# A change to a kernel

A Trainium2 kernel in raw Bass. Each change is traced through the code before it is run; then its result is given, and at the end why.

## The inputs

The reference program's inputs, by name, type and shape:

~~~text
dense_ctx: float32 [2048, 16]
ids: int32 [2048, 39]
tbl_0: float32 [1000, 16]
tbl_1: float32 [125000, 16]
tbl_2: float32 [1250, 16]
tbl_3: float32 [12500, 16]
tbl_4: float32 [125000, 16]
tbl_5: float32 [1000, 16]
tbl_6: float32 [1000, 16]
tbl_7: float32 [125000, 16]
tbl_8: float32 [1250, 16]
tbl_9: float32 [1250, 16]
tbl_10: float32 [125000, 16]
tbl_11: float32 [125000, 16]
tbl_12: float32 [1000, 16]
tbl_13: float32 [12500, 16]
tbl_14: float32 [1250, 16]
tbl_15: float32 [12500, 16]
tbl_16: float32 [1000, 16]
tbl_17: float32 [1000, 16]
tbl_18: float32 [125000, 16]
tbl_19: float32 [1000, 16]
tbl_20: float32 [125000, 16]
tbl_21: float32 [1250, 16]
tbl_22: float32 [12500, 16]
tbl_23: float32 [1250, 16]
tbl_24: float32 [125000, 16]
tbl_25: float32 [1000, 16]
tbl_26: float32 [12500, 16]
tbl_27: float32 [12500, 16]
tbl_28: float32 [1000, 16]
tbl_29: float32 [12500, 16]
tbl_30: float32 [12500, 16]
tbl_31: float32 [1000, 16]
tbl_32: float32 [125000, 16]
tbl_33: float32 [125000, 16]
tbl_34: float32 [1000, 16]
tbl_35: float32 [12500, 16]
tbl_36: float32 [12500, 16]
tbl_37: float32 [12500, 16]
tbl_38: float32 [1000, 16]
W_top1: float32 [272, 512]
b_top1: float32 [512]
W_top2: float32 [512, 256]
b_top2: float32 [256]
W_top3: float32 [256, 1]
L0_rec_w0: float32 [39, 39, 128]
L0_rec_w1: float32 [39, 64, 128]
L0_rec_w2: float32 [39, 64, 128]
L0_rec_b0: float32 [128]
L0_rec_b1: float32 [128]
L0_rec_b2: float32 [128]
~~~

## The kernel

This version passes the check below. Parts that the changes do not touch are left out, as marked.

~~~python
import numpy as np
import concourse.bass as bass
from concourse import mybir
from concourse.alu_op_type import AluOpType as ALU
from contextlib import ExitStack
BATCH, FIELDS, DIM = 2048, 39, 16
MAPS = 128
HALF = MAPS // 2
ROWS = 128
GROUPS = BATCH // ROWS
CHAN = DIM // 2
COLS = ROWS * CHAN
BANK = 512
CHUNKS = 2 * GROUPS
SHIFTS = FIELDS // 2 + 1
PER0 = 3
N0 = -(-SHIFTS // PER0)
N1 = -(-FIELDS // 2)
TILES = N1 + N0 + N1
TRIPLE = FIELDS * PER0
PERIODS = 2
FLAT = FIELDS * DIM
TURNED = -(-FLAT // 128)
PIECE = 2
PIECES = N1 // PIECE
RING0 = 4
D1, D2, D3, DENSE = 272, 512, 256, 16
CTX = 64 + DENSE
PAIRED = range(0, N1)
SQUARED = range(N1, N1 + N0)
LAST = range(N1 + N0, TILES)
PLAN = "PFPFPFPFDPFDPFDPFDVV" "FFFFFFF" "PFPFPFPFDPFDPFDPFDFV"
SPLIT, ON_DVE = "VDP", "VD"
NP, NH = 8, 5
LATE = 2
LZ = 4
SUB, SUB_D = 3, 2
KEEP_AT = 30
SUM01_AT, SUM2_AT = N1 + LZ + 2, N1 + 1
TURN_AT, COPY_AT, WRITE_AT, GATHER_AT = 13, 15, 16, 20
FIRST_PIECES = 2
OFFSET, AFTER = 3, 12
def layer_of(j):
    return 1 if j in PAIRED else 0 if j in SQUARED else 2
def rows_of(j):
    if j in SQUARED:
        u = j - N1
        return FIELDS * min(PER0, SHIFTS - PER0 * u)
    t = j if j in PAIRED else j - N1 - N0
    return HALF * min(2, FIELDS - 2 * t)
def stacked(j):
    return PLAN[j] == "V" and rows_of(j) == HALF
def rank(j, kinds):
    return sum(PLAN[i] in kinds for i in range(j))
def slot(j, kinds, ring):
    short = -rank(TILES, kinds) % ring
    whole = rank(TILES, kinds) - short * (ring - 1)
    assert whole >= 0
    r = rank(j, kinds)
    return r % ring if r < whole else (r - whole) % (ring - 1)
def pairs():
    firsts, taken = [], set()
    for j in [*PAIRED[:-2], *LAST[:-2]]:
        if j not in taken and "D" not in PLAN[j:j + 2] and slot(j + 1, PLAN, NP) == slot(j, PLAN, NP) + 1:
            firsts.append(j)
            taken |= {j, j + 1}
    return firsts
def earlier(j, kinds, ring):
    for back, upto in ((0, j), (1, TILES)):
        for i in reversed(range(upto)):
            if PLAN[i] in kinds and slot(i, kinds, ring) == slot(j, kinds, ring):
                return back, i
def gather_slots():
    free = [p for p in range(GATHER_AT + 1, 2 * TILES) if PLAN[p % TILES] != "P"]
    among = [p for p in free if p % TILES in SQUARED]
    rest = [p for p in free if p % TILES not in SQUARED]
    need = FIELDS - len(among)
    return sorted(among + [rest[i * len(rest) // need] for i in range(need)])
GATHERS = gather_slots()
DOUBLED = pairs()
FIRST_D = [next((j for j in of if PLAN[j] == "D"), None) for of in (PAIRED, LAST)]
assert all(PLAN[j] != "D" or j + SUB_D <= of[-1] for of in (PAIRED, LAST) for j in of)
class Turn:
    def __init__(self, loop, plus):
        self.loop, self.plus = loop, plus
        self.fixed, self.odd = loop is None, plus % 2
    def shift(self, n):
        return Turn(self.loop, self.plus + n)
    def number(self):
        return self.plus
    def real(self):
        return not self.fixed or 0 <= self.plus < CHUNKS
    def count(self, per, plus):
        return self.linear(2 * per, per * self.plus + plus)
    def group(self, per, plus):
        return self.linear(per, per * (self.plus // 2) + plus)
    def linear(self, per, plus):
        return plus if self.fixed else self.loop * per + plus
def turns(engine, emit, loops=GROUPS - 1):
    for j in range(TILES):
        emit(Turn(None, -1), j)
    for p in range(2 * TILES + OFFSET):
        emit(Turn(None, p // TILES), p % TILES)
    with engine.Fori(1, loops) as g:
        for p in range(OFFSET, OFFSET + 2 * TILES):
            emit(Turn(g, p // TILES), p % TILES)
    for p in range(2 * loops * TILES + OFFSET, CHUNKS * TILES + AFTER):
        emit(Turn(None, p // TILES), p % TILES)
def build(nc, a, out):
    f32, f32r, i32 = mybir.dt.float32, mybir.dt.float32r, mybir.dt.int32
    ACT, AX = mybir.ActivationFunctionType, mybir.AxisListType
    ALL = "FVDP"
    plan_f = PLAN.count("F")
    plan_r = TILES - plan_f
    x_periods = nc.dram_tensor("x_periods", (GROUPS, PERIODS, FLAT, ROWS), f32, kind="Internal").ap()
    kept = nc.dram_tensor("features", (GROUPS, 128, 2 * ROWS), f32, kind="Internal").ap()
    ctx = ExitStack()
    with ctx:
        def sb(name, shape, dt=f32):
            return ctx.enter_context(nc.sbuf_tensor(name, shape, dt))
        def ps(name, banks):
            return ctx.enter_context(nc.psum_tensor(name, [128, banks * BANK], f32))
        def sem(name):
            return ctx.enter_context(nc.semaphore(name))
        with nc.sbuf_tensor("spread_r", [128, N1, COLS], f32r) as spread_r:
# ... lines 126 to 130 left out
        ident = sb("ident", [128, 128])
        bias = sb("bias", [128, 3])
        mark = sb("mark", [128, 2])
        mark_dve = sb("mark_dve", [128, 2])
        rows_id = sb("rows_id", [ROWS, FIELDS], i32)
        all_ids = sb("all_ids", [ROWS, GROUPS, FIELDS], i32)
        landed = sb("landed", [ROWS, FIELDS, DIM])
# ... lines 138 to 144 left out
        with nc.sbuf_tensor("low", [128, NP, COLS], f32r) as low:
# ... lines 146 to 148 left out
        zacc = [ps("zacc_a", 2), ps("zacc_b", 2)]
        maps1, maps2 = ps("maps1", 2), ps("maps2", 2)
# ... lines 151 to 153 left out
        s_wload = sem("s_wload")
        s_zero = sem("s_zero")
        s_prep = sem("s_prep")
        s_fold = sem("s_fold")
        s_cast = sem("s_cast")
        s_first = sem("s_first")
        s_all = sem("s_all")
        s_ids = sem("s_ids")
        s_mark = sem("s_mark")
        s_gather = sem("s_gather")
        s_turned = sem("s_turned")
        s_x = sem("s_x")
        s_written = sem("s_written")
# ... lines 167 to 197 left out
        def n_kind(turn, j, kinds):
            at_start = sum(PLAN[i] in kinds for i in SQUARED)
            if turn.fixed and turn.number() < 0:
                return rank(j, kinds) - rank(N1, kinds)
            if turn.fixed and turn.number() == CHUNKS - 1 and j in LAST:
                return turn.count(rank(TILES, kinds), rank(j, kinds))
            return turn.count(rank(TILES, kinds), at_start + rank(j, kinds))
        def low_done(turn, j):
            if PLAN[j] == "P":
                return s_lowp, n_kind(turn, j, "P") + 1
            return s_lowv, n_kind(turn, j, ON_DVE) + 1
        def made(turn, j):
            if PLAN[j] == "D":
                return zacc[(turn.odd + 1) % 2]
            return prod[:, slot(j, ALL, NP), :]
        def n_tile(turn, j, plus=0):
            if turn.fixed and turn.number() < 0:
                return j - N1 + plus
            missing = N0 - LATE if turn.fixed and turn.number() == CHUNKS - 1 and j in LAST else 0
            return turn.count(TILES, N0 + LATE + j - missing + plus)
        def n_late(turn, j):
            return n_tile(turn, j, LATE)
        def tail(of):
            split = [j for j in of if PLAN[j] in SPLIT]
            return split[-1] if split and split[-1] + LATE >= of[-1] else None
        def n_whole(turn, of):
            end = tail(of)
            extra = 1 + (0 if end is None else end + LATE - of[-1])
            return n_tile(turn, of[-1], extra)
        def step_back(turn, j, n):
            for _ in range(n):
                j -= 1
                if j < 0:
                    turn, j = turn.shift(-1), TILES - 1
                    if turn.fixed and turn.number() < 0:
                        return None
                if not has(turn, j):
                    return None
            return turn, j
        def n_prod(turn, j):
            return turn.count(2 * N1, j if j in PAIRED else j - N0)
        def n_square(turn, j):
            return turn.shift(1).count(N0, j - N1)
        def has(turn, j):
            if j in SQUARED:
                return turn.shift(1).real()
            return turn.real()
        def before(turn, j, kinds, ring):
            back, i = earlier(j, kinds, ring)
            then = turn.shift(-back) if back else turn
            if then.fixed and not has(then, i):
                return before(then, i, kinds, ring) if then.number() >= 0 or i in LAST else None
            return then, i
        staged = spread[:, :, :].rearrange("p t c -> p (t c)")
        st0a = staged[:, 0:N0 * MAPS].rearrange("p (t s) -> p t s", s=MAPS)
        st0b = staged[:, N0 * MAPS:2 * N0 * MAPS].rearrange("p (t s) -> p t s", s=MAPS)
        st1 = staged[:, 2 * N0 * MAPS:(2 * N0 + N1) * MAPS].rearrange("p (t s) -> p t s", s=MAPS)
        st2 = staged[:, (2 * N0 + N1) * MAPS:(2 * N0 + 2 * N1) * MAPS].rearrange("p (t s) -> p t s", s=MAPS)
        at = [0]
        staged_r = spread_r[:, :, :].rearrange("p t c -> p (t c)")
        def mlp(parts, n):
            at[0] += n
            assert at[0] <= N1 * COLS
            return staged[0:parts, at[0] - n:at[0]], staged_r[0:parts, at[0] - n:at[0]]
        def cut(views, shape):
            return [v.rearrange("p (t n) -> p t n", t=shape) for v in views]
# ... lines 264 to 278 left out
        def mlp_bank(k):
            return zacc[k % 4 // 2][:, k % 2 * BANK:(k % 2 + 1) * BANK]
        w0, w1, w2 = a["L0_rec_w0"], a["L0_rec_w1"], a["L0_rec_w2"]
        PER = BANK // ROWS
        FULL = N1 - 1
        block = ctx.enter_context(nc.Block())
        def staged_tile(j):
            rows = rows_of(j)
            return (st1[0:rows, j, :] if j in PAIRED else st0a[0:rows, j - N1, :] if j in SQUARED
                    else st2[0:rows, j - N1 - N0, :])
        def weight_home(j):
            r = rank(j, SPLIT)
            return [*zacc, maps1, maps2][r // 8][:, r % 8 * MAPS:(r % 8 + 1) * MAPS]
        def w0_run(start, n):
            return w0.rearrange("h k s -> (h k) s")[start:start + (n - 1) * (FIELDS + 1) + 1:FIELDS + 1, :]
        @block.sync
        def _(sp):
            ids = a["ids"]
            sp.dma_start(rows_id[:, :], ids[0:ROWS, :]).then_inc(s_first, 16)
            sp.dma_start(all_ids[:, :, :], ids.rearrange("(g p) f -> p g f", p=ROWS)).then_inc(s_all, 16)
            sp.dma_start(ident[:, :], a["ident"]).then_inc(s_const, 16)
            for n, b in enumerate(("L0_rec_b0", "L0_rec_b1", "L0_rec_b2")):
                sp.dma_start(bias[:, n:n + 1], a[b].rearrange("(p o) -> p o", o=1)).then_inc(s_const, 16)
            for w, st in ((w1, st1), (w2, st2)):
                flat = w.rearrange("h k s -> (h k) s")
                sp.dma_start(st[:, 0:FULL, :], flat[0:FULL * 128, :].rearrange("(t p) s -> p t s", p=128)
                             ).then_inc(s_wload12, 16)
                sp.dma_start(st[0:HALF, FULL, :], flat[FULL * 128:, :]).then_inc(s_wload12, 16)
            for u, s, lo, hi in W0_RUNS:
                f, g = (lo - s) % FIELDS, (lo + PER0 * u) % FIELDS
                sp.dma_start(st0a[s * FIELDS + lo:s * FIELDS + hi, u, :], w0_run(f * FIELDS + g, hi - lo)
                             ).then_inc(s_wload, 16)
            whole = (TURNED - 1) * 128
            def group_of(n):
                return n.group(1, 0)
            def write_x(n):
                sp.wait_ge(s_x, n.group(1, 1))
                for k in range(PERIODS):
                    to = x_periods[bass.ds(group_of(n), 1), k, :, :]
                    sp.dma_start(to[:, 0:whole, :].rearrange("g (q p) b -> (g p) q b", p=128), x[:, 0:TURNED - 1, :]
                                 ).then_inc(s_written, 16)
                    sp.dma_start(to[:, whole:FLAT, :].rearrange("g p b -> (g p) b"), x[0:FLAT - whole, TURNED - 1, :]
                                 ).then_inc(s_written, 16)
            def period(n, first, rows):
                flat = x_periods[bass.ds(group_of(n), 1), :, :, :].rearrange("g k (f d) b -> (g k f) (d b)", d=DIM)
                return flat[first:first + rows, n.odd * COLS:(n.odd + 1) * COLS]
            def load_shifted(n, u):
                for s in range(rows_of(N1 + u) // FIELDS):
                    sp.dma_start(shifted[s * FIELDS:(s + 1) * FIELDS, u % RING0, :], period(n, PER0 * u, FIELDS)
                                 ).then_inc(s_shifted[u], 16)
            def load_first(n):
                sp.wait_ge(s_written, n.group(32 * PERIODS, 32 * PERIODS))
                for s in range(PER0):
                    sp.dma_start(x_thrice[s * FIELDS:(s + 1) * FIELDS, :], period(n, FIELDS - s, FIELDS)
                                 ).then_inc(s_thrice, 16)
                for u in range(RING0):
                    load_shifted(n, u)
            def load_spread(n, q):
                for h in range(2):
                    first = h * FIELDS + 2 * PIECE * q + h
                    tiles = len(range(2 * PIECE * q + h, min(FIELDS, 2 * PIECE * (q + 1)), 2))
                    src = period(n, first, 2 * tiles - 1)[0:2 * tiles - 1:2, :]
                    sp.dma_start(spread[h * HALF:(h + 1) * HALF, PIECE * q:PIECE * q + tiles, :],
                                 src.unsqueeze(0).to_broadcast([HALF, tiles, COLS])).then_inc(s_spread[q], 16)
            def emit(turn, j):
                nxt, after = turn.shift(1), turn.shift(2)
                if turn.fixed and turn.number() == -1 and j == 0:
                    write_x(nxt)
                    load_first(nxt)
                    sp.wait_ge(s_prep, 1)
                    for q in range(FIRST_PIECES):
                        load_spread(nxt, q)
                if j == WRITE_AT and not turn.odd and after.real():
                    write_x(after)
                u = j - N1 - 1 + RING0
                if RING0 <= u < N0 and nxt.real():
                    sp.wait_ge(s_square, nxt.count(N0, u - RING0 + 1))
                    load_shifted(nxt, u)
                if turn.fixed and turn.number() == -1 and j == SQUARED[-1]:
                    for q in range(FIRST_PIECES, PIECES):
                        load_spread(nxt, q)
                if j == SQUARED[-1] and after.real():
                    sp.wait_ge(s_square, nxt.count(N0, N0))
                    load_first(after)
                q = (j - LAST[0]) // PIECE
                if j in LAST and (j - LAST[0]) % PIECE == PIECE - 1 and turn.real() and nxt.real():
                    sp.wait_ge(s_prod, n_prod(turn, j) + 1)
                    load_spread(nxt, q)
            turns(sp, emit, GROUPS - 2)
            sp.wait_ge(s_prod, 2 * N1 * CHUNKS)
            wt1, wt2 = a["W_top1"], a["W_top2"]
            loads = [
# ... lines 371 to 380 left out
            for dst, src in loads:
                sp.dma_start(dst, src, allow_slow_non_contiguous=True).then_inc(s_mlp, 16)
            for n in range(4):
                sp.wait_ge(s_kept, 16 * PER * (n + 1))
                sp.dma_start(m_feats[:, PER * n:PER * (n + 1), :, :].rearrange("p g w b -> p g (w b)"),
                             kept[PER * n:PER * (n + 1), :, :].rearrange("g p c -> p g c")).then_inc(s_feats[n], 16)
            sp.wait_ge(s_hc, 28)
            sp.dma_start(out.rearrange("b o -> o b"), m_y[0:1, :]).then_inc(s_out, 16)
            sp.wait_ge(s_out, 16)
        @block.gpsimd
        def _(pool):
            tables = [a[f"tbl_{f}"] for f in range(FIELDS)]
            nc.gpsimd.memset(mark[:, :], 0.0).then_inc(s_mark, 1)
            def gather(first, last):
                for f in range(first, last):
                    nc.gpsimd.indirect_dma_start(
                        out=landed[:, f, :], out_offset=None, in_=tables[f],
                        in_offset=bass.IndirectOffsetOnAxis(ap=rows_id[:, f:f + 1], axis=0),
                    ).then_inc(s_gather, 16)
            def touch():
                nc.gpsimd.tensor_tensor(mark[:, 0:1], mark[:, 0:1], mark[:, 1:2], ALU.add).then_inc(s_mark, 1)
            def numbers(n, group):
                pool.wait_ge(s_turned, n.group(1, 0))
                pool.wait_ge(s_mark, n.group(2, -1))
                touch()
                nc.gpsimd.tensor_copy(rows_id[:, :], all_ids[:, bass.ds(group, 1), :].rearrange("p g f -> p (g f)")
                                      ).then_inc(s_ids, 1)
                pool.wait_ge(s_ids, n.group(1, 0))
                pool.wait_ge(s_mark, n.group(2, 0))
                touch()
            def low_part(turn, j):
                rows, at_ = rows_of(j), slot(j, ALL, NP)
                pool.wait_ge(s_round, n_kind(turn, j, SPLIT) + 1)
                nc.gpsimd.tensor_tensor(low[0:rows, at_, :], prod[0:rows, at_, :], high[0:rows, slot(j, SPLIT, NH), :],
                                        ALU.subtract).then_inc(s_lowp, 1)
            def emit(turn, j):
                if turn.fixed and turn.number() == -1 and j == 0:
                    pool.wait_ge(s_first, 16)
                    gather(0, FIELDS)
                    pool.wait_ge(s_all, 16)
                    numbers(turn.shift(3), 1)
                    gather(0, 12)
                if PLAN[j] == "P" and has(turn, j):
                    low_part(turn, j)
                if turn.fixed and turn.number() == -1 and j in SQUARED:
                    gather(12 + 2 * (j - N1), 14 + 2 * (j - N1))
                if turn.fixed and turn.number() == 0 and j < 13:
                    gather(26 + j, 27 + j)
                fetched = turn.shift(3 if turn.odd else 4)
                if fetched.real() and (not turn.fixed or turn.number() >= 0):
                    if j == GATHER_AT and not turn.odd:
                        numbers(fetched, fetched.group(1, 0))
                    if turn.odd * TILES + j in GATHERS:
                        f = GATHERS.index(turn.odd * TILES + j)
                        gather(f, f + 1)
            turns(pool, emit, GROUPS - 2)
        @block.scalar
        def _(act):
            act.wait_ge(s_zero, 1)
            for u, s, lo, hi in W0_RUNS:
                if (u, s) != (0, 0):
                    f, g = (lo - s) % FIELDS, (lo + PER0 * u) % FIELDS
                    act.dma_start(st0b[s * FIELDS + lo:s * FIELDS + hi, u, :], w0_run(g * FIELDS + f, hi - lo)
                                  ).then_inc(s_wload, 16)
            def cast_weights(tiles):
                for j in tiles:
                    rows = rows_of(j)
                    if PLAN[j] == "F":
                        last = nc.scalar.activation(w_plain[0:rows, rank(j, "F"), :], staged_tile(j), ACT.Copy)
                        continue
                    nc.scalar.activation(weight_home(j)[0:rows, :], staged_tile(j), ACT.Copy)
                    if stacked(j):
                        nc.scalar.activation(w_high[HALF:128, rank(j, SPLIT), :], staged_tile(j), ACT.Copy)
                    last = nc.scalar.activation(w_high[0:rows, rank(j, SPLIT), :], staged_tile(j), ACT.Copy)
                last.then_inc(s_cast, 1)
            act.wait_ge(s_wload12, 16 * 4)
            cast_weights([*PAIRED, *LAST])
            act.wait_ge(s_fold, 1)
            cast_weights(SQUARED)
            def take(turn, layer):
                z = zacc[(turn.odd + {1: 0, 0: 1, 2: 0}[layer]) % 2]
                b = bias[:, layer:layer + 1]
                if layer == 2:
                    act.wait_ge(s_mm, n_whole(turn, LAST))
                    if not turn.fixed or turn.number() > 0:
                        act.wait_ge(s_sum2, turn.count(1, 0))
                    nc.scalar.activation(direct2[:, :], z[:, :], ACT.Relu, bias=b).then_inc(s_z2, 1)
                    return
                if layer == 0:
                    act.wait_ge(s_mm, n_whole(turn, SQUARED))
                    if turn.real():
                        act.wait_ge(s_prod, turn.count(2 * N1, N1))
                        act.wait_ge(s_sum01, turn.count(1, 1))
                    to, keep, s = maps1, HALF, s_z0
                else:
                    act.wait_ge(s_mm, n_whole(turn, PAIRED))
                    if not turn.fixed or turn.number() > 0:
                        act.wait_ge(s_prod, turn.count(2 * N1, 0))
                        act.wait_ge(s_sum01, turn.count(1, 0))
                    to, keep, s = maps2, 0, s_z1
                nc.scalar.activation(to[0:HALF, :], z[0:HALF, :], ACT.Relu, bias=b[0:HALF, :])
                nc.scalar.activation(to[HALF:128, :], z[0:HALF, :], ACT.Relu, bias=b[0:HALF, :])
                nc.scalar.activation(direct01[keep:keep + HALF, :], z[HALF:128, :], ACT.Relu,
                                     bias=b[HALF:128, :]).then_inc(s, 1)
            def copy_x(n):
                act.wait_ge(s_turned, n.group(1, 1))
                if not n.fixed or n.number() > 1:
                    act.wait_ge(s_written, n.group(32 * PERIODS, 0))
                whole = (TURNED - 1) * ROWS
                nc.scalar.activation(x[:, 0:TURNED - 1, :].rearrange("p q b -> p (q b)"), maps2[:, 0:whole], ACT.Copy)
                nc.scalar.activation(x[0:FLAT - whole, TURNED - 1, :], maps2[0:FLAT - whole, whole:whole + ROWS], ACT.Copy
                                     ).then_inc(s_x, 1)
            def emit(turn, j):
                nxt, last = turn.shift(1), turn.shift(-1)
                if turn.fixed and turn.number() == -1 and j == 0:
                    copy_x(nxt)
                    act.wait_ge(s_const, 16 * 4)
                if PLAN[j] in SPLIT and has(turn, j):
                    h, rows = slot(j, SPLIT, NH), rows_of(j)
                    if j in SQUARED:
                        act.wait_ge(s_square, n_square(turn, j) + 1)
                    else:
                        act.wait_ge(s_prod, n_prod(turn, j) + 1)
                    was = before(turn, j, SPLIT, NH)
                    if was:
                        act.wait_ge(*low_done(*was))
                        act.wait_ge(s_mm, (n_late if stacked(was[1]) else n_tile)(*was) + 1)
                    nc.scalar.activation(high[0:rows, h, :], made(turn, j)[0:rows, :], ACT.Copy
                                         ).then_inc(s_round, 1)
                if j == COPY_AT and not turn.odd and turn.shift(2).real():
                    copy_x(turn.shift(2))
                if nxt.real() and j == N1 + N0 - 1 + LZ:
                    take(turn, 0)
                if j == N1 - 1 + LZ and turn.real():
                    take(turn, 1)
                if j == LZ - 1 and last.real():
                    take(last, 2)
                if j == KEEP_AT and not turn.odd and turn.shift(-2).real():
                    done = turn.shift(-2)
                    act.wait_ge(s_feat, done.group(2, 2))
                    act.dma_start(kept[bass.ds(done.group(1, 0), 1), :, :].rearrange("g p c -> p (g c)"),
                                  feat[:, :, :].rearrange("p w b -> p (w b)")).then_inc(s_kept, 16)
# ... lines 523 to 533 left out
            def high_features(n):
                act.wait_ge(s_feats[n], 16)
                nc.scalar.activation(m_fh[:, PER * n:PER * (n + 1), :, :], m_feats[:, PER * n:PER * (n + 1), :, :],
                                     ACT.Copy).then_inc(s_fh, 1)
# ... lines 538 to 555 left out
        def _(dve):
            nc.vector.memset(st0b[:, 0, :], 0.0).then_inc(s_zero, 1)
            for j in (PAIRED[-1], LAST[-1]):
                if stacked(j):
                    nc.vector.memset(w_low[HALF:128, rank(j, SPLIT), :].bitcast(f32), 0.0)
            nc.vector.memset(sums[:, :, :, :], 0.0)
            def split_weights(tiles):
                for j in tiles:
                    if PLAN[j] != "F":
                        rows = rows_of(j)
                        nc.vector.tensor_tensor(w_low[0:rows, rank(j, SPLIT), :], weight_home(j)[0:rows, :],
                                                w_high[0:rows, rank(j, SPLIT), :], ALU.subtract)
            dve.wait_ge(s_wload, 16 * N_WLOADS)
            nc.vector.tensor_tensor(st0a[0:TRIPLE, 0:N0 - 1, :], st0a[0:TRIPLE, 0:N0 - 1, :], st0b[0:TRIPLE, 0:N0 - 1, :],
                                    ALU.add)
            fewer = rows_of(N1 + N0 - 1)
            nc.vector.tensor_tensor(st0a[0:fewer, N0 - 1, :], st0a[0:fewer, N0 - 1, :], st0b[0:fewer, N0 - 1, :],
                                    ALU.add).then_inc(s_fold, 1)
            dve.wait_ge(s_cast, 1)
            split_weights([*PAIRED, *LAST])
            dve.wait_ge(s_cast, 2)
            split_weights(SQUARED)
            nc.vector.memset(mark_dve[:, :], 0.0).then_inc(s_prep, 1)
            def low_part(turn, j):
                rows = rows_of(j)
                whole, top = made(turn, j)[0:rows, :], high[0:rows, slot(j, SPLIT, NH), :]
                dve.wait_ge(s_round, n_kind(turn, j, SPLIT) + 1)
                to = high[HALF:128, slot(j, SPLIT, NH), :] if stacked(j) else low[0:rows, slot(j, ALL, NP), :]
                nc.vector.tensor_tensor(to, whole, top, ALU.subtract).then_inc(s_lowv, 1)
            def product(turn, j):
                if j - 1 in DOUBLED:
# ... lines 587 to 590 left out
                for was in held:
                    if stacked(was[1]):
                        dve.wait_ge(*low_done(*was))
                held = [was for was in held if not stacked(was[1])]
                if held:
                    late = {was: 0 if PLAN[was[1]] == "F" else LATE for was in held}
                    was = max(held, key=lambda w: w[0].plus * TILES + w[1] + late[w])
                    dve.wait_ge(s_mm, n_tile(*was, late[was]) + 1)
                if j == FIRST_D[0] and (not turn.fixed or turn.number() > 0):
                    dve.wait_ge(s_z2, turn.count(1, 0))
                if j == FIRST_D[1] and turn.shift(1).real():
                    dve.wait_ge(s_z0, turn.count(1, 2))
# ... lines 603 to 646 left out
            def feature(turn, which):
                dve.wait_ge((s_sum01, s_sum2)[which], turn.count(1, 1))
                if which == 0 and (not turn.fixed or turn.number() > 1):
                    dve.wait_ge(s_kept, turn.group(16, 0))
                nc.vector.tensor_tensor(feat[:, which, :],
                                        sums[:, which, 0, :], sums[:, which, 1, :], ALU.add).then_inc(s_feat, 1)
            def emit(turn, j):
                nxt, last = turn.shift(1), turn.shift(-1)
                if has(turn, j):
                    product(turn, j)
                for kind, behind in (("D", SUB_D), ("V", SUB)):
                    then, i = (turn, j - behind) if j >= behind else (last, j - behind + TILES)
                    if PLAN[i] == kind and has(then, i):
                        low_part(then, i)
                if turn.real() and 0 <= j - SUM01_AT < 3:
                    channel_sum(turn, 0, j - SUM01_AT)
                if turn.real() and turn.odd and j == SUM01_AT + 3:
                    feature(turn, 0)
                if turn.fixed and turn.number() == CHUNKS and j == SUB:
                    split_top()
                sum2_at = LZ + 2 if turn.fixed and turn.number() == CHUNKS else SUM2_AT
                if last.real() and 0 <= j - sum2_at < 3:
                    channel_sum(last, 1, j - sum2_at)
                if last.real() and last.odd and j == sum2_at + 3:
                    feature(last, 1)
            def split_top():
                nc.vector.memset(m_wc.bitcast(f32), 0.0)
                nc.vector.memset(m_ctx.bitcast(f32), 0.0).then_inc(s_gaps, 1)
                dve.wait_ge(s_gaps, 1)
                dve.wait_ge(s_mlp, 16 * MLP_LOADS)
                nc.vector.tensor_copy(m_w1h, m_w1)
                for at_ in (0, 64):
                    nc.vector.tensor_copy(m_wc[at_:at_ + DENSE, :], m_w1d)
                nc.vector.tensor_copy(m_w2h, m_w2).then_inc(s_fold, 1)
                dve.wait_ge(s_fold, 2)
                nc.vector.tensor_tensor(m_wc[32:32 + DENSE, :], m_w1d, m_wc[0:DENSE, :], ALU.subtract)
                nc.vector.tensor_tensor(m_w1l, m_w1, m_w1h, ALU.subtract).then_inc(s_top, 1)
                nc.vector.tensor_tensor(m_w2l, m_w2, m_w2h, ALU.subtract).then_inc(s_top, 1)
            turns(dve, emit)
            def low_features(n):
                dve.wait_ge(s_fh, n + 1)
                part = slice(PER * n, PER * (n + 1))
                nc.vector.tensor_tensor(m_fl[:, part, :, :], m_feats[:, part, :, :], m_fh[:, part, :, :],
                                        ALU.subtract).then_inc(s_fl, 1)
            for i in range(2):
                dve.wait_ge(s_dense_c, i + 1)
                cols = slice(i * COLS, (i + 1) * COLS)
                nc.vector.tensor_tensor(m_ctx[64:CTX, cols], sides[i][0:DENSE, :], m_ctx[0:DENSE, cols],
                                        ALU.subtract).then_inc(s_ctx, 1)
            low_features(0)
            for n in range(4):
                for m in range(4):
                    dve.wait_ge(s_h1h, 4 * n + m + 1)
                    i = n % 2 * 4 + m
                    nc.vector.tensor_tensor(m_h1l[:, i, :], m_h1[:, i, :], m_h1h[:, i, :], ALU.subtract
# ... lines 702 to 705 left out
        def _(pe):
            def contract(turn, j):
                layer = layer_of(j)
                z = zacc[(turn.odd + {1: 0, 0: 1, 2: 0}[layer]) % 2]
                rows = rows_of(j)
                of = {1: PAIRED, 0: SQUARED, 2: LAST}[layer]
                first, last = j == of[0], j == of[-1] and tail(of) is None
                if first and layer == 1:
                    pe.wait_ge(s_z0, turn.count(1, 1))
                    if not turn.fixed or turn.number() > 0:
                        pe.wait_ge(s_z1, turn.count(1, 0))
                if first and layer == 0 and turn.real():
                    if not turn.fixed or turn.number() > 0:
                        pe.wait_ge(s_z2, turn.count(1, 0))
                if first and layer == 2:
                    pe.wait_ge(s_z1, turn.count(1, 1))
                def mm(hf, w, x, start, stop):
                    return nc.tensor.matmul(z[:, hf * BANK:(hf + 1) * BANK], w, x[:, hf * BANK:(hf + 1) * BANK],
                                            start=start, stop=stop)
                if PLAN[j] == "F":
                    if j in SQUARED:
                        pe.wait_ge(s_square, n_square(turn, j) + 1)
                    else:
                        pe.wait_ge(s_prod, n_prod(turn, j) + 1)
                    x = prod[0:rows, slot(j, ALL, NP), :]
                    for hf in range(2):
                        done = mm(hf, w_plain[0:rows, rank(j, "F"), :], x, first, last)
                else:
                    h, r = slot(j, SPLIT, NH), rank(j, SPLIT)
                    if stacked(j):
                        return None
                    pe.wait_ge(s_round, n_kind(turn, j, SPLIT) + 1)
                    for hf in range(2):
                        mm(hf, w_low[0:rows, r, :], high[0:rows, h, :], first, False)
                    for hf in range(2):
                        done = mm(hf, w_high[0:rows, r, :], high[0:rows, h, :], False, False)
                return done
            def contract_low(turn, j):
# ... lines 744 to 746 left out
                last = j == tail({1: PAIRED, 0: SQUARED, 2: LAST}[layer])
                pe.wait_ge(*low_done(turn, j))
                x = low[0:rows, slot(j, ALL, NP), :]
                if stacked(j):
# ... lines 751 to 755 left out
                    cols = slice(hf * BANK, (hf + 1) * BANK)
                    done = nc.tensor.matmul(z[:, cols], w_high[0:rows, r, :], x[:, cols], start=False, stop=last)
                return done
            def turn_x(n):
                pe.wait_ge(s_gather, n.group(16 * FIELDS, 16 * FIELDS))
                if not n.fixed or n.number() > 2:
                    pe.wait_ge(s_prod, n.shift(-2).count(2 * N1, 0))
                nc.tensor.matmul(maps2[:, 0:2], ident[:, :], ident[:, 0:2], start=True, stop=True)
                flat = landed[:, :, :].rearrange("p f d -> p (f d)")
                for q in range(TURNED):
                    n_ = min(128, FLAT - q * 128)
                    done = nc.tensor.transpose(maps2[0:n_, q * ROWS:(q + 1) * ROWS], flat[:, q * 128:q * 128 + n_],
                                               ident[:, :])
                done.then_inc(s_turned, 1)
            def emit(turn, j):
                if turn.fixed and turn.number() == -1 and j == 0:
                    pe.wait_ge(s_const, 16 * 4)
                    pe.wait_ge(s_prep, 1)
                    turn_x(turn.shift(1))
                if has(turn, j):
                    done = contract(turn, j)
                    then = step_back(turn, j, LATE)
                    if then and PLAN[then[1]] in SPLIT:
                        done = contract_low(*then)
                    done.then_inc(s_mm, 1)
                if turn.fixed and (turn.number(), j) in (
                        (-1, SQUARED[-1]), (CHUNKS - 1, PAIRED[-1]), (CHUNKS - 1, TILES - 1)):
                    for i in range(j - LATE + 1, j + 1):
                        if PLAN[i] in SPLIT:
                            done = contract_low(turn, i)
                        else:
                            done = nc.tensor.matmul(zacc[1 if j in SQUARED else 0][0:2, 0:2], ident[0:2, 0:2], ident[0:2, 0:2],
                                                    start=True, stop=True)
                        done.then_inc(s_mm, 1)
                if j == TURN_AT and not turn.odd and turn.shift(2).real():
                    turn_x(turn.shift(2))
            turns(pe, emit)
            pe.wait_ge(s_mlp, 16 * MLP_LOADS)
            for n in range(4):
                for g in range(PER):
# ... lines 796 to 834 left out
MLP_LOADS = 10
MLP_STEPS = [(layer, n, m) for layer, n in ((1, 0), (1, 1), (2, 0), (1, 2), (3, 0), (2, 1), (1, 3), (3, 1), (2, 2),
                                            (2, 3), (3, 2), (3, 3)) for m in range({1: 4, 2: 2, 3: 1}[layer])]
def w0_runs():
    runs = []
    for j in range(SHIFTS):
        u, s = divmod(j, PER0)
        cuts = sorted({0, s, FIELDS - PER0 * u, FIELDS})
        runs += [(u, s, lo, hi) for lo, hi in zip(cuts, cuts[1:])]
    return runs
W0_RUNS = w0_runs()
N_WLOADS = 2 * len(W0_RUNS) - sum(u == s == 0 for u, s, _, _ in W0_RUNS)
def kernel(**inputs):
# ... lines 848 to 853 left out
    for name, x in given.items():
        arrays[f"in_{name}"] = x
        args[name] = nc.dram_tensor(f"in_{name}", x.shape, mybir.dt.from_np(x.dtype), kind="ExternalInput").ap()
    out = nc.dram_tensor("out", (BATCH, 1), mybir.dt.float32, kind="ExternalOutput").ap()
# ... lines 858 to 860 left out
~~~

## The check

Each version is built for the chip and then run in the instruction-level simulator with its race detector on. The run must end, and the outputs must be finite and agree with the reference within bounds. A version can fail by a data race, a semaphore race, a deadlock, NaN or inf, wrong values, a read of memory that it has not written, or a refusal by the build. The simulator fills memory that was never written with NaN and refuses most reads of bytes that still belong to an earlier tile.

## Change 1, to the kernel above

~~~diff
--- before.py
+++ after.py
@@ -38,7 +38,9 @@
 KEEP_AT = 30
 SUM01_AT, SUM2_AT = N1 + LZ + 2, N1 + 1
 TURN_AT, COPY_AT, WRITE_AT, GATHER_AT = 13, 15, 16, 20
-FIRST_PIECES = 2
+EARLY_BLOCKS = 3
+BLOCKS = [range(FIELDS)[128 // DIM * q:128 // DIM * (q + 1)] for q in range(TURNED)]
+STAGE_AT = 13
 OFFSET, AFTER = 3, 12
 def layer_of(j):
     return 1 if j in PAIRED else 0 if j in SQUARED else 2
@@ -157,6 +159,10 @@
         s_fold = sem("s_fold")
         s_cast = sem("s_cast")
         s_first = sem("s_first")
+        s_first_g = [sem(f"s_first_g{q}") for q in range(TURNED)]
+        s_first_t = sem("s_first_t")
+        s_first_x = sem("s_first_x")
+        s_first_w = sem("s_first_w")
         s_all = sem("s_all")
         s_ids = sem("s_ids")
         s_mark = sem("s_mark")
@@ -249,10 +255,12 @@
                 return before(then, i, kinds, ring) if then.number() >= 0 or i in LAST else None
             return then, i
         staged = spread[:, :, :].rearrange("p t c -> p (t c)")
-        st0a = staged[:, 0:N0 * MAPS].rearrange("p (t s) -> p t s", s=MAPS)
-        st0b = staged[:, N0 * MAPS:2 * N0 * MAPS].rearrange("p (t s) -> p t s", s=MAPS)
-        st1 = staged[:, 2 * N0 * MAPS:(2 * N0 + N1) * MAPS].rearrange("p (t s) -> p t s", s=MAPS)
-        st2 = staged[:, (2 * N0 + N1) * MAPS:(2 * N0 + 2 * N1) * MAPS].rearrange("p (t s) -> p t s", s=MAPS)
+        def stage(first, n):
+            at_ = STAGE_AT * COLS + first * MAPS
+            assert at_ + n * MAPS <= N1 * COLS
+            return staged[:, at_:at_ + n * MAPS].rearrange("p (t s) -> p t s", s=MAPS)
+        st0a, st0b = stage(0, N0), stage(N0, N0)
+        st1, st2 = stage(2 * N0, N1), stage(2 * N0 + N1, N1)
         at = [0]
         staged_r = spread_r[:, :, :].rearrange("p t c -> p (t c)")
         def mlp(parts, n):
@@ -288,6 +296,8 @@
                     else st2[0:rows, j - N1 - N0, :])
         def weight_home(j):
             r = rank(j, SPLIT)
+            if r >= 24:
+                r += TURNED
             return [*zacc, maps1, maps2][r // 8][:, r % 8 * MAPS:(r % 8 + 1) * MAPS]
         def w0_run(start, n):
             return w0.rearrange("h k s -> (h k) s")[start:start + (n - 1) * (FIELDS + 1) + 1:FIELDS + 1, :]
@@ -304,10 +314,11 @@
                 sp.dma_start(st[:, 0:FULL, :], flat[0:FULL * 128, :].rearrange("(t p) s -> p t s", p=128)
                              ).then_inc(s_wload12, 16)
                 sp.dma_start(st[0:HALF, FULL, :], flat[FULL * 128:, :]).then_inc(s_wload12, 16)
-            for u, s, lo, hi in W0_RUNS:
-                f, g = (lo - s) % FIELDS, (lo + PER0 * u) % FIELDS
-                sp.dma_start(st0a[s * FIELDS + lo:s * FIELDS + hi, u, :], w0_run(f * FIELDS + g, hi - lo)
-                             ).then_inc(s_wload, 16)
+            def load_w0(runs):
+                for u, s, lo, hi in runs:
+                    f, g = (lo - s) % FIELDS, (lo + PER0 * u) % FIELDS
+                    sp.dma_start(st0a[s * FIELDS + lo:s * FIELDS + hi, u, :], w0_run(f * FIELDS + g, hi - lo)
+                                 ).then_inc(s_wload, 16)
             whole = (TURNED - 1) * 128
             def group_of(n):
                 return n.group(1, 0)
@@ -327,7 +338,10 @@
                     sp.dma_start(shifted[s * FIELDS:(s + 1) * FIELDS, u % RING0, :], period(n, PER0 * u, FIELDS)
                                  ).then_inc(s_shifted[u], 16)
             def load_first(n):
-                sp.wait_ge(s_written, n.group(32 * PERIODS, 32 * PERIODS))
+                if n.fixed and n.number() < 2:
+                    sp.wait_ge(s_first_w, 16 * PERIODS * TURNED)
+                else:
+                    sp.wait_ge(s_written, n.group(32 * PERIODS, 0))
                 for s in range(PER0):
                     sp.dma_start(x_thrice[s * FIELDS:(s + 1) * FIELDS, :], period(n, FIELDS - s, FIELDS)
                                  ).then_inc(s_thrice, 16)
@@ -340,14 +354,26 @@
                     src = period(n, first, 2 * tiles - 1)[0:2 * tiles - 1:2, :]
                     sp.dma_start(spread[h * HALF:(h + 1) * HALF, PIECE * q:PIECE * q + tiles, :],
                                  src.unsqueeze(0).to_broadcast([HALF, tiles, COLS])).then_inc(s_spread[q], 16)
+            def write_block(q):
+                rows = min(128, FLAT - 128 * q)
+                if q < TURNED - 1:
+                    sp.wait_ge(s_first_x, q + 1)
+                else:
+                    sp.wait_ge(s_x, 1)
+                for k in range(PERIODS):
+                    sp.dma_start(x_periods[0, k, 128 * q:128 * q + rows, :], x[0:rows, q, :]).then_inc(s_first_w, 16)
+            third = -(-len(W0_RUNS) // EARLY_BLOCKS)
+            for q in range(TURNED):
+                load_w0(W0_RUNS[third * q:third * (q + 1)])
+                write_block(q)
+                if q < EARLY_BLOCKS:
+                    sp.wait_ge(s_first_w, 16 * PERIODS * (q + 1))
+                    for piece in (2 * q, 2 * q + 1):
+                        load_spread(Turn(None, 0), piece)
             def emit(turn, j):
                 nxt, after = turn.shift(1), turn.shift(2)
                 if turn.fixed and turn.number() == -1 and j == 0:
-                    write_x(nxt)
                     load_first(nxt)
-                    sp.wait_ge(s_prep, 1)
-                    for q in range(FIRST_PIECES):
-                        load_spread(nxt, q)
                 if j == WRITE_AT and not turn.odd and after.real():
                     write_x(after)
                 u = j - N1 - 1 + RING0
@@ -355,7 +381,8 @@
                     sp.wait_ge(s_square, nxt.count(N0, u - RING0 + 1))
                     load_shifted(nxt, u)
                 if turn.fixed and turn.number() == -1 and j == SQUARED[-1]:
-                    for q in range(FIRST_PIECES, PIECES):
+                    sp.wait_ge(s_prep, 1)
+                    for q in range(2 * EARLY_BLOCKS, PIECES):
                         load_spread(nxt, q)
                 if j == SQUARED[-1] and after.real():
                     sp.wait_ge(s_square, nxt.count(N0, N0))
@@ -391,12 +418,12 @@
         def _(pool):
             tables = [a[f"tbl_{f}"] for f in range(FIELDS)]
             nc.gpsimd.memset(mark[:, :], 0.0).then_inc(s_mark, 1)
-            def gather(first, last):
+            def gather(first, last, of=None):
                 for f in range(first, last):
                     nc.gpsimd.indirect_dma_start(
                         out=landed[:, f, :], out_offset=None, in_=tables[f],
                         in_offset=bass.IndirectOffsetOnAxis(ap=rows_id[:, f:f + 1], axis=0),
-                    ).then_inc(s_gather, 16)
+                    ).then_inc(of or s_gather, 16)
             def touch():
                 nc.gpsimd.tensor_tensor(mark[:, 0:1], mark[:, 0:1], mark[:, 1:2], ALU.add).then_inc(s_mark, 1)
             def numbers(n, group):
@@ -416,7 +443,8 @@
             def emit(turn, j):
                 if turn.fixed and turn.number() == -1 and j == 0:
                     pool.wait_ge(s_first, 16)
-                    gather(0, FIELDS)
+                    for q, fields in enumerate(BLOCKS):
+                        gather(fields[0], fields[-1] + 1, s_first_g[q])
                     pool.wait_ge(s_all, 16)
                     numbers(turn.shift(3), 1)
                     gather(0, 12)
@@ -437,11 +465,24 @@
         @block.scalar
         def _(act):
             act.wait_ge(s_zero, 1)
-            for u, s, lo, hi in W0_RUNS:
-                if (u, s) != (0, 0):
-                    f, g = (lo - s) % FIELDS, (lo + PER0 * u) % FIELDS
-                    act.dma_start(st0b[s * FIELDS + lo:s * FIELDS + hi, u, :], w0_run(g * FIELDS + f, hi - lo)
-                                  ).then_inc(s_wload, 16)
+            def load_w0(runs):
+                for u, s, lo, hi in runs:
+                    if (u, s) != (0, 0):
+                        f, g = (lo - s) % FIELDS, (lo + PER0 * u) % FIELDS
+                        act.dma_start(st0b[s * FIELDS + lo:s * FIELDS + hi, u, :], w0_run(g * FIELDS + f, hi - lo)
+                                      ).then_inc(s_wload, 16)
+            def copy_block(q):
+                rows = min(128, FLAT - 128 * q)
+                if q < TURNED - 1:
+                    act.wait_ge(s_first_t, q + 1)
+                else:
+                    act.wait_ge(s_turned, 1)
+                nc.scalar.activation(x[0:rows, q, :], maps2[0:rows, q * ROWS:(q + 1) * ROWS], ACT.Copy
+                                     ).then_inc(s_first_x if q < TURNED - 1 else s_x, 1)
+            middle = len(W0_RUNS) // 2
+            load_w0(W0_RUNS[:middle])
+            copy_block(0)
+            load_w0(W0_RUNS[middle:])
             def cast_weights(tiles):
                 for j in tiles:
                     rows = rows_of(j)
@@ -454,9 +495,14 @@
                     last = nc.scalar.activation(w_high[0:rows, rank(j, SPLIT), :], staged_tile(j), ACT.Copy)
                 last.then_inc(s_cast, 1)
             act.wait_ge(s_wload12, 16 * 4)
-            cast_weights([*PAIRED, *LAST])
+            cast_weights(PAIRED)
+            copy_block(1)
+            cast_weights(LAST)
+            copy_block(2)
             act.wait_ge(s_fold, 1)
             cast_weights(SQUARED)
+            copy_block(3)
+            copy_block(4)
             def take(turn, layer):
                 z = zacc[(turn.odd + {1: 0, 0: 1, 2: 0}[layer]) % 2]
                 b = bias[:, layer:layer + 1]
@@ -484,8 +530,10 @@
                                      bias=b[HALF:128, :]).then_inc(s, 1)
             def copy_x(n):
                 act.wait_ge(s_turned, n.group(1, 1))
-                if not n.fixed or n.number() > 1:
-                    act.wait_ge(s_written, n.group(32 * PERIODS, 0))
+                if n.fixed and n.number() < 4:
+                    act.wait_ge(s_first_w, 16 * PERIODS * TURNED)
+                else:
+                    act.wait_ge(s_written, n.group(32 * PERIODS, -32 * PERIODS))
                 whole = (TURNED - 1) * ROWS
                 nc.scalar.activation(x[:, 0:TURNED - 1, :].rearrange("p q b -> p (q b)"), maps2[:, 0:whole], ACT.Copy)
                 nc.scalar.activation(x[0:FLAT - whole, TURNED - 1, :], maps2[0:FLAT - whole, whole:whole + ROWS], ACT.Copy
@@ -493,7 +541,6 @@
             def emit(turn, j):
                 nxt, last = turn.shift(1), turn.shift(-1)
                 if turn.fixed and turn.number() == -1 and j == 0:
-                    copy_x(nxt)
                     act.wait_ge(s_const, 16 * 4)
                 if PLAN[j] in SPLIT and has(turn, j):
                     h, rows = slot(j, SPLIT, NH), rows_of(j)
@@ -572,8 +619,10 @@
             nc.vector.tensor_tensor(st0a[0:fewer, N0 - 1, :], st0a[0:fewer, N0 - 1, :], st0b[0:fewer, N0 - 1, :],
                                     ALU.add).then_inc(s_fold, 1)
             dve.wait_ge(s_cast, 1)
-            split_weights([*PAIRED, *LAST])
+            split_weights(PAIRED)
             dve.wait_ge(s_cast, 2)
+            split_weights(LAST)
+            dve.wait_ge(s_cast, 3)
             split_weights(SQUARED)
             nc.vector.memset(mark_dve[:, :], 0.0).then_inc(s_prep, 1)
             def low_part(turn, j):
@@ -756,22 +805,29 @@
                     cols = slice(hf * BANK, (hf + 1) * BANK)
                     done = nc.tensor.matmul(z[:, cols], w_high[0:rows, r, :], x[:, cols], start=False, stop=last)
                 return done
+            def turn_block(q):
+                rows = min(128, FLAT - q * 128)
+                flat = landed[:, :, :].rearrange("p f d -> p (f d)")
+                return nc.tensor.transpose(maps2[0:rows, q * ROWS:(q + 1) * ROWS], flat[:, q * 128:q * 128 + rows],
+                                           ident[:, :])
+            def turn_first():
+                for q in range(TURNED):
+                    pe.wait_ge(s_first_g[q], 16 * len(BLOCKS[q]))
+                    turn_block(q).then_inc(s_first_t if q < TURNED - 1 else s_turned, 1)
             def turn_x(n):
-                pe.wait_ge(s_gather, n.group(16 * FIELDS, 16 * FIELDS))
+                pe.wait_ge(s_gather, n.group(16 * FIELDS, 0))
                 if not n.fixed or n.number() > 2:
                     pe.wait_ge(s_prod, n.shift(-2).count(2 * N1, 0))
                 nc.tensor.matmul(maps2[:, 0:2], ident[:, :], ident[:, 0:2], start=True, stop=True)
-                flat = landed[:, :, :].rearrange("p f d -> p (f d)")
                 for q in range(TURNED):
-                    n_ = min(128, FLAT - q * 128)
-                    done = nc.tensor.transpose(maps2[0:n_, q * ROWS:(q + 1) * ROWS], flat[:, q * 128:q * 128 + n_],
-                                               ident[:, :])
+                    done = turn_block(q)
                 done.then_inc(s_turned, 1)
             def emit(turn, j):
                 if turn.fixed and turn.number() == -1 and j == 0:
                     pe.wait_ge(s_const, 16 * 4)
+                    turn_first()
+                if turn.fixed and turn.number() == -1 and j == N1:
                     pe.wait_ge(s_prep, 1)
-                    turn_x(turn.shift(1))
                 if has(turn, j):
                     done = contract(turn, j)
                     then = step_back(turn, j, LATE)
~~~

### Trace

1. Hunks in order.
 - Constants: FIRST_PIECES goes; EARLY_BLOCKS=3, BLOCKS (fields 0-7, 8-15, 16-23, 24-31, 32-38) and STAGE_AT=13 arrive.
 - Eight new semaphores: five `s_first_g`, then `s_first_t`, `s_first_x`, `s_first_w`.
 - Staging of weights moves up inside `spread`.
 - `weight_home` adds TURNED when r >= 24.
 - SP: `load_w0`, `write_block`, early `load_spread`; `load_first` waits differently; `s_prep` wait moves to j == SQUARED[-1].
 - Pool: first gathers signal `s_first_g[q]`.
 - ACT: `copy_block`, casts cut in three, `copy_x` waits differently.
 - DVE: three `s_cast` waits.
 - PE: `turn_block`, `turn_first`; `turn_x` waits on a count less by one group; `s_prep` wait moves to j == N1.

2. Staging range. N0=7, N1=20, so 14+40=54 tiles of 128 columns, 6912 in all. The start is 13*1024=13312 and the end 20224 <= 20480. Spread tiles 13 to 19 hold the weights. Early pieces 0 to 5 cover tiles 0 to 11. Piece 6 covers tiles 12 and 13, and now follows `sp.wait_ge(s_prep, 1)`. `s_prep` follows `s_cast` 3, hence all ACT reads of the staging. No overlap.

3. Does an early piece read DRAM not yet written? Pieces 2q and 2q+1 take fields 8q to 8q+7, the h=0 half from period 0 and the h=1 half from period 1 (`h * FIELDS + 2 * PIECE * q + h`). `write_block(q)` writes rows 128q to 128q+127, the same eight fields, in both periods. The wait is for 16*2*(q+1): 32, 64, 96, each the whole count issued so far. Since each wait needs every increment then issued, mixed completions cannot satisfy it early. Closed.

4. Group counts.
 - `turn_x(2)` waits for `n.group(624, 0)` = 624. Group 1 gathers are 12, then 14 in SQUARED of turn -1, then 13 in turn 0: 39*16=624.
 - In the loop with plus 2 the count is 624(g+1), matching groups 1 to g+1.
 - `load_first`: n=0 and 1 use `s_first_w` 160 = 10 writes*16; n=2 uses 64, the four DMAs of `write_x(2)`; loop 64(g+1).
 - `copy_x(2)` waits for 160; the loop's n=Turn(g,2) waits for 64g, the writes out of x for group g. At g=1 that is 64.
 - `s_x` is 1 after block 4, and `write_x(2)` waits for 2. `s_turned` is 1 after block 4, and `copy_x(2)` waits for 2. The counts hold.

5. Is `rows_id` or `landed` overwritten early? `numbers` waits for `s_turned` >= 1, carried by the fifth transpose, after PE waited on all five `s_first_g`. Matmuls complete in order, so all reads of `landed` are over. Closed.

6. Deadlock? SP waits for `s_first_x` 1, which needs ACT block 0, PE block 0, Pool's gather and `ident`; those DMAs are issued earlier. ACT waits for `s_fold` after blocks 0 to 2. DVE's fold needs every w0 load; SP issues the last third at q=2 before waiting for `s_first_x` 3, and needs only 2 to get there. ACT issues both halves of its own loads before the casts. No cycle.

7. PE's moved `s_prep` wait. The first contraction of turn -1 is tile 20 = N1, since `has` refuses PAIRED there. Every contraction into zacc therefore follows weight splitting. The transposes, however, now precede it, so PSUM must be examined by bank.

8. Ranks: PAIRED has 7 F and 13 split tiles; LAST has 8 F and 12 split tiles; SQUARED is all F. There are 25 split tiles, ranks 0 to 24. Only tile 46 has r=24, now 29: `maps2` columns 640 to 767, 64 rows. Transposes write columns 0 to 639. The bytes are disjoint. But a bank is 512 columns: block 4 is columns 512 to 623 or more precisely `q * ROWS` to 640, in bank 1, as is tile 46's weight. PE's block 4 waits only for `s_first_g[4]`; ACT's write of that home and DVE's `split_weights(LAST)` read wait for no transpose of block 4. Partitions 0 to 63 are shared.

9. A correction of wording: block 4 occupies all columns 512 to 639, with 112 partitions. The bank conclusion is unchanged.

10. Does the copy pipeline keep banks apart? `copy_block(0)` waits for `s_first_t` >= 1, then reads `maps2` columns 0 to 127. PE next waits for `s_first_g[1]` and writes columns 128 to 255. Both are bank 0, all quadrants. Nothing makes PE wait for `s_first_x`. Blocks 1 to 3 repeat this. The Trainium skill's PSUM page states that a TensorE write and a ScalarE read of one bank and quadrant collide even at disjoint columns, and that it must be guarded by bank. In the code before, `turn_x` ran all five transposes before the one `s_turned` increment, so ACT's copy followed them all.

11. Casts against splits. `s_cast` 1 releases DVE to read ranks 0 to 12 while ACT writes ranks 13 to 24. Rank 12 is `zacc_b` column 512, rank 13 column 640: the same bank 1. DVE's read of rank 12 and ACT's writes of ranks 13 to 15 have no order. Formerly one `s_cast` covered both lists, so this pair is new too.

12. Does dropping the two-column matmul matter in `turn_first`? It cleared only bank 0's bits, while block 4 lies in bank 1, where repeated transposes gave right values in the passing version. So that omission does not by itself point to wrong sums. `of or s_gather`, the eight extra semaphores and ACT reading PSUM into SBUF raise no legality question.

13. Weighing. The semaphore counts, DRAM order and staging all hold, and byte ranges in PSUM are disjoint. Three same-bank pairs are unordered: PE transposes against ACT copies in `maps2`, block 4 against tile 46's weight, and ACT casts against DVE splits in `zacc_b`. The first is the likeliest, met at the start, though actual overlap depends on gather timing. The forecast is a PSUM bank conflict reported as a data race; a pass remains possible if only bytes or actual simultaneity count.

Verdict before the run: it fails with a data race (chance of passing: 38 in 100).

### Result

The version failed with a data race.

~~~text
PsumBankConflict: PSUM bank conflict (core 0): PE WRITE(maps2) and the earlier Activation READ(maps2) both use PSUM bank 6, partitions 0-31, and nothing orders them: the earlier instruction is Activation instruction #25 and engine PE is only synchronized with Activation instructions through #0.
Prior Instruction I-1755 : ACT Activation wait:S[s_first_t]>=1 out=[dt.float32@x_set:[[640, 128], [1, 128]]] in=[dt.float32@maps2_set:[[1024, 128], [1, 128]], 0, 1, 0] func=ActivationFunctionType.Copy  update:S[s_first_x]++1
Current Instruction I-4167 :  PE Matmult wait:S[s_first_g1]>=128 out=[dt.float32@maps2_set+128:[[1024, 128], [1, 128]]] in=[dt.float32@ident_set:[[128, 128], [1, 128]], dt.float32@landed_set+128:[[624, 128], [1, 128]]] start_tensor_calc=True stop_tensor_calc=True is_transpose=True tile_size=(128, 128) tile_position=(0, 0)  update:S[s_first_t]++1
~~~

## Trying a fix

Step 10 found this fault: the PE write of `maps2_set+128`, released by `s_first_g1` >= 128, meets the Activation read I-1755 in bank 6. PE needs `s_first_x`. Steps 8 and 11 name two further pairs; `s_prep` before block 4 and bank-separated weight homes order or part them.

~~~diff
--- before.py
+++ after.py
@@ -297,6 +297,8 @@
         def weight_home(j):
             r = rank(j, SPLIT)
+            if r >= rank(N1, SPLIT):
+                r += -rank(N1, SPLIT) % 4
             if r >= 24:
-                r += TURNED
+                r += 4
             return [*zacc, maps1, maps2][r // 8][:, r % 8 * MAPS:(r % 8 + 1) * MAPS]
         def w0_run(start, n):
@@ -814,4 +816,8 @@
                 for q in range(TURNED):
                     pe.wait_ge(s_first_g[q], 16 * len(BLOCKS[q]))
+                    if q:
+                        pe.wait_ge(s_first_x, q)
+                    if q == TURNED - 1:
+                        pe.wait_ge(s_prep, 1)
                     turn_block(q).then_inc(s_first_t if q < TURNED - 1 else s_turned, 1)
             def turn_x(n):
~~~

Each later transpose follows the previous copy, and block 4 follows every weight split. LAST homes become 16 to 23 and 28 to 31, filling `maps2` exactly to column 1023; PAIRED homes stay in banks 0 to 3. `s_prep` needs copies 0 to 2 at most, so no wait cycle appears. The remaining risk is a fault hidden by the first conflict, perhaps in buffers whose lines are left out. Chance of passing: 82 in 100.

The patched version passed the check.

The pass confirms the combined patch, not each hunk alone; it was not run on a chip. It cures the fault. `s_prep` also orders `copy_block(4)` against the split of tile 46. It gives up overlap of copies with the next transposes, and of block 4 with the weight work; `s_first_x` >= 4 also holds block 4 for copy 3, in the other bank. The later `s_prep` wait at `j == N1` is now redundant.

## Why change 1 failed

The rule comes from the message and the Trainium skill's PSUM page: a TensorE write and a ScalarE access of one bank and quadrant need an order, even at disjoint columns. Formerly one `s_turned` increment after all five transposes protected these lines.

A run on a chip could go wrong. The page reports that such overlap raises PSUM_COLLISION, with wrong reads. Whether these two overlap depends on gather timing (not run).

The trace in hindsight. Step 10 decided it.

Step 8 is false in "columns 512 to 623": block 4 fills columns 512 to 639, with 112 partitions, as step 9 corrects. Step 10's "Blocks 1 to 3 repeat this", read of the copies, holds for blocks 1 and 2 only: after copy 3 the next transpose, block 4, lies in the other bank. Step 13's three pairs leave out a fourth: `copy_block(4)` and DVE's split of tile 46 both read bank 1 of `maps2` on partitions 0 to 63, and nothing orders them.

Step 13's doubt whether only bytes or simultaneity count is settled: the checker asks for order by bank.

The second pairs, steps 8 and 11, follow from the code but were not reported (not run alone). In the patched version rank 12 stays in bank 1 of `zacc_b` while the LAST homes begin in `maps1`, which parts step 11's pair. Four LAST homes, ranks 21 to 24, now lie in bank 1 of `maps2`, the first on block 4's own columns 512 to 639, so the `s_prep` wait before block 4 guards shared bytes as well as the bank.

To carry over. When one batch of PSUM writes with a single completion signal is cut into pieces that another engine reads one by one, check by bank and 32-partition quadrant whether each later write waits for the earlier reads there, even at disjoint columns.
